# A change to a kernel

A Trainium2 kernel in raw Bass. Each change is traced through the code before it is run; then its result is given, and at the end why.

## The inputs

From the reference program:

~~~python
kernel_name = 'mk_gnn_ffn_d2_gnn_r16_f707b8'
~~~

The reference program's inputs, by name, type and shape:

~~~text
x: float32 [3125, 256]
src: int32 [100000]
dst: int32 [100000]
edge_attr_64: float32 [100000, 64]
L0_gnn_W1: float32 [320, 512]
L0_gnn_b1: float32 [512]
L0_gnn_W2: float32 [512, 256]
L0_gnn_b2: float32 [256]
L0_ffn_gate_w: float32 [256, 16]
L0_ffn_gate_b: float32 [16]
L0_ffn_w1: float32 [16, 256, 512]
L0_ffn_w2: float32 [16, 256, 512]
L0_ffn_w3: float32 [16, 512, 256]
L1_gnn_W: float32 [256, 256]
L1_gnn_b: float32 [256]
L1_ffn_attention_mask: float32 [8, 1, 1, 256]
L1_ffn_wr: float32 [256, 1]
L1_ffn_br: float32 [1]
L1_ffn_w1: float32 [256, 1024]
L1_ffn_b1: float32 [1024]
L1_ffn_w2: float32 [1024, 256]
L1_ffn_b2: float32 [256]
~~~

## The kernel

This version passes the check below. Parts that the changes do not touch are left out, as marked.

~~~python
from contextlib import ExitStack
import concourse.bass as bass
from concourse import mybir
ALU = mybir.AluOpType
ACT = mybir.ActivationFunctionType
AX = mybir.AxisListType
F32 = mybir.dt.float32
BF16 = mybir.dt.bfloat16
F16 = mybir.dt.float16
I32 = mybir.dt.int32
U32 = mybir.dt.uint32
STOP = 9
SPLIT, SC_PRE, SC_L0, SC_MLP, SC_GAP, SC_MOE = 1000, 20, 2, 18, 20, 8
N = 3125
NT = 25
D = 256
NE = 100000
E0 = 782
EL = NE - 127 * E0
EC = 784
GE = 1024
NG = 98
NQ = NG + NT - 1
LASTROW = (NE - GE) // 8
PADS = NG * GE - NE
RA = 8
NX = 16
HID = 512
NS = 64
SC = 1024
NV = 26
VW = NV * 128
NA = NT * 128 * VW
PADNODE = 4095
KEEP = 1561
LNEPS = 1e-5
class Token:
    def __init__(self, sem, val):
        self.sem, self.val = sem, val
class Queues:
    def __init__(self, sems):
        self.sems = sems
        self.count = {e: 0 for e in sems}
        self.todo = {e: [] for e in ("sp", "act", "pool", "dve", "pe")}
        self.dcount = {}
        self.last = {}
    def put(self, eng, fn, *after, sig=True, chain=None):
        if chain is None:
            chain = eng == "dve"
        after = [a for a in after if a is not None]
        if chain and self.count[eng]:
            after.append(Token(self.sems[eng], self.count[eng]))
        if sig:
            self.count[eng] += 1
        self.todo[eng].append((fn, after, (self.sems[eng], 1) if sig else None))
        return Token(self.sems[eng], self.count[eng])
    def ahead(self, eng, fn, *after):
        self.todo[eng].append((fn, list(after), None))
    def dma(self, eng, sem, fn, *after):
        after = [a for a in after if a is not None]
        self.dcount[sem.name] = self.dcount.get(sem.name, 0) + 16
        self.todo[eng].append((fn, after, (sem, 16)))
        self.last[sem.name] = Token(sem, self.dcount[sem.name])
        return self.last[sem.name]
    def dma_if(self, eng, flag, moves, *after):
        toks = []
        for sem, _ in moves:
# ... lines 68 to 70 left out
        def go(e):
            with e.If(flag(e)):
                for sem, start in moves:
                    start(e).then_inc(sem, 16)
            with e.Else():
                for sem, _ in moves:
                    e.sem_inc(sem, 16)
        self.todo[eng].append((go, [a for a in after if a is not None], None))
        return toks
    def landed(self):
        return list(self.last.values())
    def run(self, eng, e):
        seen = {}
        for fn, after, inc in self.todo[eng]:
            for t in after:
                if seen.get(t.sem.name, 0) < t.val:
                    e.wait_ge(t.sem, t.val)
                    seen[t.sem.name] = t.val
            ins = fn(e)
            if inc:
                ins.then_inc(*inc)
def program(nc, x, src, dst, attr, gW1, gb1, gW2, gb2, gate_w, gate_b, ew1, ew2, ew3,
            cW, cb, amask, wr, br, fw1, fb1, fw2, fb2, out):
    ctx = ExitStack()
    with ctx:
        def sb(name, shape, dt=F32):
            return ctx.enter_context(nc.sbuf_tensor(name, shape, dt))
        def sem(name):
            return ctx.enter_context(nc.semaphore(name))
        PS = [ctx.enter_context(nc.psum_tensor(f"ps{i}", [128, 512], F32)) for i in range(8)]
        q = Queues({e: sem("s_" + e) for e in ("act", "pool", "dve", "pe")})
        put, dma = q.put, q.dma
        def V(fn, *after, **k):
            return put("dve", fn, *after, **k)
        def A(fn, *after, **k):
            return put("act", fn, *after, **k)
        def P(fn, *after, **k):
            return put("pe", fn, *after, **k)
        def G(fn, *after, **k):
            return put("pool", fn, *after, **k)
        X = sb("X", [128, NT, D])
        XB = sb("XB", [128, NT, D])
        ident = sb("ident", [128, 128])
        iof = sb("iof", [128, 128])
        iop = sb("iop", [128, 1])
        tri = sb("tri", [128, 128])
        low = sb("low", [128, 128])
        ones = sb("ones", [128, 128])
# ... lines 119 to 123 left out
        b2g = sb("b2g", [128, D])
# ... lines 125 to 137 left out
        st6 = sb("st6", [128, NT, 6])
        mv = sb("mv", [128, NT, 2])
        rs = sb("rs", [128, NT])
        nm = sb("nm", [128, NT])
# ... lines 142 to 144 left out
        HB = 24512
        arena = sb("arena", [128, HB])
        epsc = sb("epsc", [128, 1])
        class Cut:
            def __init__(self, at=0):
                self.at = at
            def __call__(self, shape, dt=F32, parts=128):
# ... lines 152 to 162 left out
                if len(shape) == 2:
                    v = v.rearrange("p (a b) -> p a b", b=shape[1])
                elif len(shape) == 3:
                    v = v.rearrange("p (a b c) -> p a b c", b=shape[1], c=shape[2])
                return v
        xs_d = nc.dram_tensor("xs_scr", [NS * 128, D], F32).ap()
        ys_d = nc.dram_tensor("ys_scr", [NS * 128, D], F32).ap()
        yt_d = nc.dram_tensor("yt_scr", [NT * 128, D], F32).ap()
        a_d = nc.dram_tensor("a_scr", [NA], F16).ap()
        dp_d = nc.dram_tensor("dp_scr", [NG * GE], I32).ap()
        wt_d = nc.dram_tensor("wt_scr", [NT * 128], F32).ap()
        def bc(ap, axis, n):
            v = ap.unsqueeze(axis)
            shape = list(v.shape)
            shape[axis] = n
            return v.broadcast_to(shape)
        s_ld = [sem(f"s_ld{i}") for i in range(8)]
        ca = Cut()
        azero = ca([VW], F16)
        early = ca.at
        dsti, srci, vi, v2, s1, s2 = (ca([EC], I32) for _ in range(6))
        junk = ca([EC], BF16)
# ... lines 185 to 187 left out
        t_azm = G(lambda e: e.memset(azero, 0.0))
        def edges(s_, to, frm):
            k = V(lambda e: e.memset(to[:, EL:EC], PADNODE))
            dma("sp", s_, lambda e: e.dma_start(to[0:127, 0:E0], frm[0:127 * E0].rearrange("(p c) -> p c", c=E0)), k)
            return dma("sp", s_, lambda e: e.dma_start(to[127:128, 0:EL], frm[127 * E0:NE].rearrange("(p c) -> p c", c=EL)))
        t_dst = edges(s_ld[0], dsti, dst)
# ... lines 194 to 203 left out
        for t in range(NT):
            t_az = dma("sp", s_az, lambda e, t=t: e.dma_start(
                a_d[t * 128 * VW:(t + 1) * 128 * VW].rearrange("(p c) -> p c", c=VW), azero), t_azm)
        s_z = sem("s_z")
        azf = arena[:, 0:512]
        for i in range(32):
            t_zero = dma("sp", s_z, lambda e, i=i: e.dma_start(
                xs_d[i * 256:(i + 1) * 256, :].rearrange("(p r) d -> p (r d)", p=128), azf), t_azm)
        for i in range(5):
            t_zero = dma("sp", s_z, lambda e, i=i: e.dma_start(
                yt_d[i * 640:(i + 1) * 640, :].rearrange("(p r) d -> p (r d)", p=128), arena[:, 0:1280]), t_azm)
        t_xz = V(lambda e: e.memset(X[:, NT - 1, :], 0.0))
        t_edges = [t_dst, t_src]
        s_x = sem("s_x")
        dma("act", s_x, lambda e: e.dma_start(X[:, 0:NT - 1, :], x[0:(NT - 1) * 128, :].rearrange("(t p) d -> p t d", p=128)),
            *t_edges)
        t_x = dma("act", s_x, lambda e: e.dma_start(X[0:N - (NT - 1) * 128, NT - 1, :], x[(NT - 1) * 128:N, :]), t_xz)
        row = lambda v: v.rearrange("(a n) -> a n", a=1)
        dma("act", s_ld[2], lambda e: e.dma_start(w1a[:, :], gW1[0:64, :]))
# ... lines 223 to 227 left out
        t_w0 = dma("act", s_ld[2], lambda e: e.dma_start(gb[:, :], row(gate_b).broadcast_to([128, NX])))
# ... lines 229 to 234 left out
        t_w1 = dma("act", s_ld[3], lambda e: e.dma_start(fb2r[:, :], row(fb2).broadcast_to([128, D])))
        def iota(ap, pattern, base=0, cm=0):
            return G(lambda e: e.iota(ap, pattern=pattern, base=base, channel_multiplier=cm,
                                      allow_small_or_imprecise_dtypes=True))
# ... lines 239 to 241 left out
        ios = ca([NT - 1])
# ... lines 243 to 257 left out
        t_io = iota(io64[:, :], [[1, NS]])
        V(lambda e: e.memset(ones[:, :], 1.0))
        V(lambda e: e.memset(epsc[:, :], LNEPS))
        V(lambda e: e.tensor_scalar(ident[:, :], iof[:, :], iop[:, 0:1], None, ALU.is_equal), t_io)
        V(lambda e: e.tensor_scalar(tri[:, :], iof[:, :], iop[:, 0:1], None, ALU.is_gt))
        V(lambda e: e.tensor_scalar(low[:, :], iof[:, :], iop[:, 0:1], None, ALU.is_lt))
        t_cst = V(lambda e: e.tensor_scalar(padc[:, :], iop[:, :], float(N - (NT - 1) * 128), None, ALU.is_ge))
        cur = [keyA, keyB]
        v0 = sb("v0", [128, 1])
        slo = sb("slo", [128, EC], BF16)
        shi = sb("shi", [128, EC], BF16)
        acnt = sb("acnt", [128, EC], F16)
        vidx = sb("vidx", [128, NV], U32)
        def stage(kbit, jbit):
            a, b = cur
            j = 1 << jbit
            if kbit >= 10:
                va = a[:, :].rearrange("p (m two j) -> p m two j", two=2, j=j)
                vb = b[:, :].rearrange("p (m two j) -> p m two j", two=2, j=j)
                V(lambda e: e.tensor_tensor(vb[:, :, 0, :], va[:, :, 0, :], va[:, :, 1, :], ALU.min))
                V(lambda e: e.tensor_tensor(vb[:, :, 1, :], va[:, :, 0, :], va[:, :, 1, :], ALU.max), chain=False)
            else:
                k = 1 << kbit
                va = a[:, :].rearrange("p (g up m two j) -> p g up m two j", up=2, two=2, j=j, m=k // (2 * j))
                vb = b[:, :].rearrange("p (g up m two j) -> p g up m two j", up=2, two=2, j=j, m=k // (2 * j))
                ops = [(0, 0, ALU.min), (0, 1, ALU.max), (1, 0, ALU.max), (1, 1, ALU.min)]
                for i, (up, w, op) in enumerate(ops):
                    V(lambda e, up=up, w=w, op=op: e.tensor_tensor(
                        vb[:, :, up, :, w, :], va[:, :, up, :, 0, :], va[:, :, up, :, 1, :], op), chain=(i == 0))
            cur.reverse()
# ... lines 288 to 293 left out
        V(lambda e: e.tensor_scalar(vi, vi, 7, None, ALU.logical_shift_right))
        V(lambda e: e.scalar_tensor_tensor(key, s1, float(128 * VW), s2, ALU.mult, ALU.add))
        V(lambda e: e.scalar_tensor_tensor(key, v2, float(VW), key, ALU.mult, ALU.add))
        V(lambda e: e.scalar_tensor_tensor(key, vi, 128.0, key, ALU.mult, ALU.add))
        V(lambda e: e.tensor_tensor(v0[:, :], dsti[:, 0:1], iop[:, :], ALU.add), chain=False)
        V(lambda e: e.tensor_copy(slo[:, :], s2))
        t_sk = V(lambda e: e.tensor_copy(shi[:, :], s1))
        def sort_rows(a, b):
            for kbit in range(a, b):
                for jbit in range(kbit - 1, -1, -1):
                    stage(kbit, jbit)
        sort_rows(1, 10)
        cntp = ca([NT - 1])
        sta = ca([NT - 1])
        S = ca([NT])
        hq = ca([NQ])
# ... lines 310 to 314 left out
        qlast = ca([NT], I32)
        r1 = Cut(ca.at)([6, 512])
        Di = ca([GE], I32)
        Df = ca([GE])
        ca([1024])
        drel = ca([NQ, 8], BF16)
        tmp = ca([NQ])
        for h in range(1, NT):
            t = A(lambda e, h=h: e.activation(junk, dsti, ACT.Sign, bias=ios[:, h - 1:h], scale=2.0,
                                              accum_out=cntp[:, h - 1:h]), t_dst, t_io, chain=True)
        t = P(lambda e: e.matmul(PS[3][:, 0:NT - 1], ones[:, :], cntp, start=True, stop=True), t, t_cst)
        V(lambda e: e.tensor_scalar(sta, PS[3][:, 0:NT - 1], -0.5, 64.0 * EC, ALU.mult, ALU.add), t)
        fl = big.rearrange("p a b -> p (a b)")[:, 0:(NT - 1) * (NG - 1)].rearrange("p (a b) -> p a b", b=NG - 1)
        V(lambda e: e.tensor_tensor(fl, bc(sta, 2, NG - 1), bc(iog, 1, NT - 1), ALU.is_ge))
        V(lambda e: e.tensor_reduce(S[:, 1:NT], fl, AX.X, ALU.add))
        V(lambda e: e.memset(S[:, 0:1], 0.0))
        V(lambda e: e.tensor_tensor(S[:, 1:NT], S[:, 1:NT], ioh, ALU.add))
# ... lines 332 to 339 left out
        V(lambda e: e.tensor_reduce(hq, big, AX.X, ALU.add))
        V(lambda e: e.tensor_tensor(tmp, ioq, hq, ALU.subtract))
        t_goff = V(lambda e: e.tensor_scalar(goff, tmp, 128.0, float(LASTROW), ALU.mult, ALU.min))
        V(lambda e: e.tensor_tensor(keep[:, 1:NQ], hq[:, 1:NQ], hq[:, 0:NQ - 1], ALU.is_equal))
        V(lambda e: e.tensor_scalar(qlast[:, 0:NT - 1], S[:, 1:NT], -1.0, None, ALU.add))
        t_ql = V(lambda e: e.memset(qlast[:, NT - 1:NT], NQ - 1))
        sort_rows(10, 11)
        srt, same = cur
        V(lambda e: e.memset(same[:, 0:1], 0.0))
        V(lambda e: e.tensor_tensor(same[:, 1:EC + 1], srt[:, 1:EC + 1], srt[:, 0:EC], ALU.is_equal))
        V(lambda e: e.tensor_tensor_scan(acnt[:, :], same[:, 0:EC], ones[:, 0:1].broadcast_to([128, EC]), 0.0,
                                         ALU.mult, ALU.add))
        aidx = srt[:, 0:EC].bitcast(U32)
        t_idx = V(lambda e: e.scalar_tensor_tensor(aidx, same[:, 1:EC + 1], float(1 << 24), srt[:, 0:EC],
                                                   ALU.mult, ALU.add))
        s_A = [sem(f"s_A{i}") for i in range(4)]
        t_A = [None] * 4
        done = [0]
        def scatter(n):
            for c in range(done[0], min(done[0] + n, E0)):
                t_A[c % 4] = dma("pool", s_A[c % 4], lambda e, c=c: e.indirect_dma_start(
                    a_d.rearrange("(a b) -> a b", b=1), bass.IndirectOffsetOnAxis(ap=aidx[:, c:c + 1], axis=0),
                    acnt[:, c:c + 1], None, bounds_check=NA - 1, oob_is_err=False), t_idx, t_az)
            done[0] = min(done[0] + n, E0)
# ... lines 364 to 366 left out
        for hf in range(2):
            for r in range(4):
                t = P(lambda e, hf=hf, r=r: e.transpose(PS[4 + hf][:, r * NQ:(r + 1) * NQ], Dr[:, 4 * hf + r, :],
                                                        ident[0:NQ, 0:NQ]), t_Df)
            t_dr.append(V(lambda e, hf=hf: e.tensor_copy(
                drel[:, :, 4 * hf:4 * hf + 4], PS[4 + hf][:, 0:4 * NQ].rearrange("p (r q) -> p q r", q=NQ)), t))
        def ln_stats(t, *after):
            V(lambda e: e.bn_stats(st6[:, t, :], X[:, t, :]), *after)
            return V(lambda e: e.bn_aggr(mv[:, t, :], st6[:, t, :]))
        def ln_scale(a, b, after):
            k = A(lambda e: e.activation(rs[:, a:b], mv[:, a:b, 1], ACT.Sqrt, bias=epsc[:, 0:1]), after)
            V(lambda e: e.reciprocal(rs[:, a:b], rs[:, a:b]), k)
            return ln_shift(a, b)
        def ln_shift(a, b):
            return V(lambda e: e.scalar_tensor_tensor(nm[:, a:b], mv[:, a:b, 0], -1.0, rs[:, a:b], ALU.mult, ALU.mult))
        def ln_apply(t, dest, *after):
            return A(lambda e: e.activation(dest, X[:, t, :], ACT.Identity, bias=nm[:, t:t + 1], scale=rs[:, t:t + 1]),
                     *after)
        for t in range(NT):
            k = ln_stats(t, t_x)
        k = ln_scale(0, NT, k)
        t_xh0 = [ln_apply(t, XB[:, t, :], k) for t in range(NT)]
        ring = ca([RA, 512])
        DB = 6
        lo = ca([DB, 8, 65], BF16)
        oh = ca([DB, 128, 8], BF16)
        store = Cut(early)([NQ, 65])
        agg = sb("agg", [128, NT, 65])
        s_ring = [sem(f"s_ring{i}") for i in range(RA)]
# ... lines 396 to 403 left out
        def load_attr(k):
            def go(e):
                r = e.value_load(goff[0:1, k:k + 1], min_val=0, max_val=LASTROW)
                return e.dma_start(ring[:, k % RA, :], attr_v[bass.ds(r, 128), :])
            t_ld[k] = dma("sp", s_ring[k % RA], go, t_goff, t_mm.get(k - RA))
        def split_attr(k):
            s, a = k % DB, k % RA
            on = G if k // 2 % SPLIT == SPLIT - 1 else V
            t_r1[k] = on(lambda e: e.tensor_tensor(r1f[:, s:s + 2, :, :], ringf[:, a:a + 2, :, :], ringb[:, a:a + 2, :, :, 1],
                                                   ALU.subtract), t_ld[k], t_ld[k + 1], t_mm.get(k - DB + 1), *t_dr,
                          chain=False)
        qv = {}
        def note_last(h):
            def go(e):
                qv[h] = e.value_load(qlast[0:1, h:h + 1], min_val=0, max_val=NQ - 1)
            q.ahead("dve", go, t_ql)
# ... lines 420 to 423 left out
        def keep_sum(j):
            if j == 0:
                t_st[j] = V(lambda e: e.tensor_copy(store[:, 0, :], PS[0][:, 0:65]), t_mm[0])
            else:
                t_st[j] = V(lambda e: e.scalar_tensor_tensor(
                    store[:, j, :], store[:, j - 1, :], keep[:, j:j + 1], PS[j % 4][:, 0:65], ALU.mult, ALU.add), t_mm[j],
                    t_st[j - 1], chain=False)
# ... lines 431 to 456 left out
                keep_sum(k - 1)
        keep_sum(NQ - 2)
        keep_sum(NQ - 1)
        t_xb = [G(lambda e, t=t: e.tensor_tensor(X[:, t, :], X[:, t, :], b2g[:, :], ALU.add), t_xh0[t], t_w0)
                for t in range(NT)]
        V(lambda e: e.memset(agg[:, 0, 0:1], 0.0), t_az, t_zero)
        for h in range(NT):
            t_pk = V(lambda e, h=h: e.tensor_copy(agg[:, h, :], store[:, bass.ds(qv[h], 1), :].rearrange("p a b -> p (a b)")),
                     t_st[NQ - 1], chain=(h == 0))
        cn = sb("cn", [128, NT])
        V(lambda e: e.tensor_scalar(cn[:, :], agg[:, :, 64], 1.0, None, ALU.max))
        V(lambda e: e.reciprocal(cn[:, :], cn[:, :]))
        t_agg = V(lambda e: e.tensor_tensor(agg[:, :, 0:64], agg[:, :, 0:64], bc(cn[:, :], 2, 64), ALU.mult))
        t_l0 = t_agg
        ca = Cut()
        CT = ca([2, 3, 512])
        HT = ca([2, 4, 512])
# ... lines 474 to 479 left out
        mlp_end = ca.at
        groups = [list(range(a, min(a + 4, NT))) for a in range(0, NT, 4)]
        t_ct, t_ht, t_tp, t_hmm, t_omm, t_x1, t_xh1, t_lg = {}, {}, {}, {}, {}, {}, {}, {}
# ... lines 483 to 487 left out
            def count(c):
                for r in range(8):
                    t_d[c] = P(lambda e, c=c, r=r: e.matmul(
                        PS[7][:, 0:NT], ohl[:, c % 4, :, r], ohh[:, (c // 2) % 3, 8 * (c % 2) + r, :],
                        start=(c == 0 and r == 0), stop=(c == EC // 8 - 1 and r == 7)),
                        oh_tok[c], t_hh[c // 2], free.get(7), sig=(r == 7))
# ... lines 494 to 514 left out
        def step_bg(n):
            for _ in range(n):
                next(bg, None)
        free = {}
        def turned(bank, tiles, src_of, parts, *after):
            n = 128 * len(tiles)
            for j, t in enumerate(tiles):
                k = P(lambda e, j=j, t=t: e.transpose(PS[bank][0:parts, j * 128:(j + 1) * 128], src_of(t), ident[:, :]),
                      free.get(bank), *after, sig=(j == len(tiles) - 1))
            return k, n
# ... lines 525 to 540 left out
        def hidden(gi):
            g, s = groups[gi], gi % 2
            n = 128 * len(g)
            for c in range(4):
# ... lines 545 to 551 left out
                t_ht[(gi, c)] = A(lambda e, c=c, z=z: e.activation(HT[:, s, c, 0:n], z[:, 0:n], ACT.Relu,
                                                                   bias=b1g[:, c:c + 1]), k, t_omm.get(gi - 2))
                transposes(gi + 1, (c,) if c < 3 else ())
                if c % 2:
                    step_bg(1)
            t_hmm[gi] = k
        def output(gi):
            g, s = groups[gi], gi % 2
            for j, t in enumerate(g):
                z = PS[2 + 3 * (t % 2)][:, 0:256]
                for c in range(4):
                    k = P(lambda e, j=j, c=c, z=z: e.matmul(z, HT[:, s, c, j * 128:(j + 1) * 128], w2g[:, c, :],
                                                            start=(c == 0), stop=(c == 3)), t_ht[(gi, c)],
                          t_x1.get(t - 2), sig=(c == 3))
                t_x1[t] = V(lambda e, t=t, z=z: e.tensor_tensor(X[:, t, :], X[:, t, :], z, ALU.add), k, t_xb[t])
                kk = ln_stats(t)
                if j < 2:
                    gate_turn(gi - 1, j)
            if len(g) < 2:
                gate_turn(gi - 1, 1)
            t_omm[gi] = k
            kk = ln_scale(g[0], g[-1] + 1, kk)
            for t in g:
                t_xh1[t] = ln_apply(t, XB[:, t, :], t_tp[(gi, 2)], kk)
        def gate_turn(gi, c):
            if not 0 <= gi < len(groups):
                return
            g = groups[gi]
            k, n = turned(c, g, lambda t, c=c: XB[:, t, c * 128:(c + 1) * 128], 128, t_xh1[g[-1]])
            free[c] = t_lg[("c", gi, c)] = A(lambda e, c=c, n=n: e.activation(XT1[:, c, 0:n], PS[c][:, 0:n],
                                                                              ACT.Identity), k,
                                             t_lg.get(("m", gi - 1)), t_l0)
# ... lines 584 to 601 left out
        mlp_end = ca.at
        def two_best(gi):
            a, b = groups[gi][0], groups[gi][-1] + 1
            V(lambda e: e.tensor_reduce(sm[:, a:b], lg[:, a:b, :], AX.X, ALU.max))
            k = V(lambda e: e.tensor_tensor(ex[:, a:b, :], lg[:, a:b, :], bc(sm[:, a:b], 2, NX), ALU.subtract))
            k = A(lambda e: e.activation(ex[:, a:b, :], ex[:, a:b, :], ACT.Exp), k)
            V(lambda e: e.tensor_reduce(sm[:, a:b], ex[:, a:b, :], AX.X, ALU.add), k)
            V(lambda e: e.reciprocal(sm[:, a:b], sm[:, a:b]))
            V(lambda e: e.tensor_tensor(ex[:, a:b, :], ex[:, a:b, :], bc(sm[:, a:b], 2, NX), ALU.mult))
            for t in range(a, b):
                V(lambda e, t=t: e.max(mx[:, t, :], ex[:, t, :]), chain=(t == a))
            for t in range(a, b):
                V(lambda e, t=t: e.max_index(mi[:, t, :], mx[:, t, :], ex[:, t, :]), chain=(t == a))
        transposes(0, (0, 1, 2))
        for gi in range(len(groups) + 2):
# ... lines 617 to 629 left out
        s_out = sem("s_out")
        def finish(tok):
            dma("sp", s_out, lambda e: e.dma_start(out[0:(NT - 1) * 128, :].rearrange("(t p) d -> p t d", p=128),
                                                   X[:, 0:NT - 1, :]), tok)
            return dma("sp", s_out, lambda e: e.dma_start(out[(NT - 1) * 128:N, :], X[0:N - (NT - 1) * 128, NT - 1, :]), tok)
        def stages_after():
# ... lines 636 to 638 left out
            M = ca([NT * 2, NX])
# ... lines 640 to 705 left out
            NW = 3
            starts = [0, 22, 43]
            def sl(i):
                return starts[i % NW] + i // NW
# ... lines 710 to 727 left out
            def loads(i):
                s, m = i % NW, sl(i)
                def fresh(e):
                    return e.value_load(newx[0:1, m:m + 1], min_val=0, max_val=1)
                def w(v, W, n):
                    def go(e):
                        r = e.value_load(ei[0:1, m:m + 1], min_val=0, max_val=NX - 1)
                        return e.dma_start(W[:, s, :, :], v[:, bass.ds(r * n, n), :])
                    return go
                a, b = q.dma_if("sp", fresh, [(s_w[0][s], w(v1, W1, 2)), (s_w[1][s], w(v2, W2, 2))],
                                t_ei, t_slot, tB.get(i - NW))
                c, = q.dma_if("sp", fresh, [(s_w[2][s], w(v3, W3, 4))], tD.get(i - NW))
                t_wl[i] = (a, b, c)
            def load_x(i):
                t_xl[i] = dma("sp", s_xs[i % 4], lambda e: e.dma_start(xsb[:, i % 4, :], xs_d[sl(i) * 128:(sl(i) + 1) * 128, :]),
                              t_sc, tA.get(i - 4))
            def stA(i):
                for c in range(2):
                    tA[i] = P(lambda e, c=c: e.transpose(PS[4][:, c * 128:(c + 1) * 128],
                                                         xsb[:, i % 4, c * 128:(c + 1) * 128], ident[:, :]),
                              t_xl[i], tx.get(i - 1), sig=(c == 1))
                tx[i] = A(lambda e: e.activation(xT[:, i % 2, :], PS[4][:, 0:256], ACT.Identity), tA[i], tB.get(i - 2))
# ... lines 750 to 764 left out
            def stD(i):
                s = i % NW
                for c in range(4):
                    tD[i] = P(lambda e, c=c: e.matmul(PS[6][:, 0:256], hid[:, i % 2, c * 128:(c + 1) * 128], W3[:, s, c, :],
                                                      start=(c == 0), stop=(c == 3)), thid[i], t_wl[i][2],
                              tyb.get(i - 1), sig=(c == 3))
                tyb[i] = V(lambda e: e.tensor_copy(yb[:, i % 4, :], PS[6][:, 0:256]), tD[i], tst.get(i - 4))
                tst[i] = dma("sp", s_yb[i % 4], lambda e: e.dma_start(ys_d[sl(i) * 128:(sl(i) + 1) * 128, :], yb[:, i % 4, :]),
                             tyb[i])
            s_yb = [sem(f"s_yb{i}") for i in range(4)]
            for i in range(min(NW, NS)):
                loads(i)
            for i in range(4):
                load_x(i)
            stA(0)
            for i in range(NS + 1):
# ... lines 781 to 786 left out
                if i:
                    stD(i - 1)
                    if i - 1 + NW < NS:
                        loads(i - 1 + NW)
                scatter(SC_MOE)
            scatter(E0)
            ca = Cut(0)
            dv = ca([128])
            vrow = ca([128])
            vall = ca([NV])
            vc = ca([NV, 128], BF16)
            ca = Cut(0)
            CT2 = ca([2, 2, 512])
            yv = ca([NV, D])
            yr = ca([NV, D])
            yl = ca([NV, D], BF16)
            RG = 16
            gr = Cut(ca.at)([RG, D])
            NAB = 3
            ab = ca([NAB, VW], F16)
            cw = ca
            yhb = yv.bitcast(BF16).rearrange("p j (f two) -> p j f two", two=2)
            yrb = yr.bitcast(BF16).rearrange("p j (f two) -> p j f two", two=2)
            s_g = [sem(f"s_g{i}") for i in range(RG)]
            s_yt = [sem(f"s_yt{i}") for i in range(len(groups))]
            s_yv = [sem(f"s_yv{i}") for i in range(NV)]
            s_ab = [sem(f"s_ab{i}") for i in range(NAB)]
            t_g, t_c2, t_yt, t_yv, t_yr, t_yl, t_ab, t_ap, t_ev = ({} for _ in range(9))
            def fetch(a):
                t_g[a] = dma("pool", s_g[a % RG], lambda e: e.indirect_dma_start(
                    gr[:, a % RG, :], None, ys_d, bass.IndirectOffsetOnAxis(ap=gidx[:, a:a + 1], axis=0)),
                    tst[NS - 1], tst[NS - 2], tst[NS - 3], tst[NS - 4], t_c2.get(a - RG), tD[NS - 1])
            t_v = G(lambda e: e.iota(vall, pattern=[[128, NV]], base=0, channel_multiplier=1,
                                     allow_small_or_imprecise_dtypes=True), tD[NS - 1])
            for a in range(RG):
                fetch(a)
            k = V(lambda e: e.tensor_scalar(dv, ident[:, :], v0[:, 0:1], None, ALU.mult), tD[NS - 1])
            k = P(lambda e: e.matmul(PS[6][:, 0:128], ones[:, :], dv, start=True, stop=True), k, tyb[NS - 1])
            V(lambda e: e.tensor_copy(vrow, PS[6][:, 0:128]), k)
            V(lambda e: e.tensor_tensor(vc, bc(vall, 2, 128), bc(vrow, 1, NV), ALU.is_ge), t_v)
            V(lambda e: e.tensor_reduce(dv[:, 0:NV], vc, AX.X, ALU.add))
            V(lambda e: e.tensor_scalar(dv[:, 0:NV], dv[:, 0:NV], 1.0, None, ALU.max))
            V(lambda e: e.tensor_tensor(vall, vall, dv[:, 0:NV], ALU.subtract))
            t_vidx = V(lambda e: e.tensor_scalar(vidx[:, :], vall, 1.0, float(N - 1), ALU.add, ALU.min))
            def combine(gi):
                a, b = groups[gi][0], groups[gi][-1] + 1
                for t in range(a, b):
                    for j in range(2):
                        i = 2 * t + j
                        t_c2[i] = V(lambda e, t=t, j=j, i=i: e.scalar_tensor_tensor(
                            X[:, t, :], gr[:, i % RG, :], top[:, t, j:j + 1], X[:, t, :], ALU.mult, ALU.add), t_g[i])
                        if i + RG < NT * 2:
                            fetch(i + RG)
                    kk = ln_stats(t)
                k = A(lambda e: e.activation(rs[:, a:b], mv[:, a:b, 1], ACT.Sqrt, bias=epsc[:, 0:1]), kk)
                V(lambda e: e.reciprocal(rs[:, a:b], rs[:, a:b]), k)
                V(lambda e: e.tensor_tensor(rs[:, a:b], rs[:, a:b], dinv[:, a:b], ALU.mult), sorted_tok["dinv"])
                kx = ln_shift(a, b)
                for t in range(a, b):
                    kk = ln_apply(t, XB[:, t, :], t_sc, kx)
                    t_yt[gi] = dma("sp", s_yt[gi], lambda e, t=t: e.dma_start(yt_d[t * 128:(t + 1) * 128, :], XB[:, t, :]), kk)
            v_of = [[j for j in range(NV) if min(j, NT - 1) in g] for g in groups]
            def rows(gi):
                for j in v_of[gi]:
                    t_yv[j] = dma("pool", s_yv[j], lambda e, j=j: e.indirect_dma_start(
                        yv[:, j, :], None, yt_d, bass.IndirectOffsetOnAxis(ap=vidx[:, j:j + 1], axis=0)),
                        t_yt[gi], t_yt.get(gi - 1), t_vidx)
            def split_rows(gi):
                for j in v_of[gi]:
                    t_yr[j] = V(lambda e, j=j: e.tensor_tensor(yr[:, j, :], yv[:, j, :], yhb[:, j, :, 1], ALU.subtract), t_yv[j])
                    t_yl[j] = V(lambda e, j=j: e.tensor_tensor(yl[:, j, :], yr[:, j, :], yrb[:, j, :, 1], ALU.subtract))
            for gi in range(len(groups) + 3):
                if gi < len(groups):
                    combine(gi)
                if 2 <= gi < len(groups) + 2:
                    rows(gi - 2)
                if gi > 2:
                    split_rows(gi - 3)
            def load_a(t):
                t_ab[t] = dma("sp", s_ab[t % NAB], lambda e: e.dma_start(
                    ab[:, t % NAB, :], a_d[t * 128 * VW:(t + 1) * 128 * VW].rearrange("(p c) -> p c", c=VW)),
                    *t_A, t_c2[NT * 2 - 1], t_ap.get(t - NAB))
            def apply(t):
                z = PS[5 + t % 2][:, 0:256]
                for j in range(NV):
                    lhs = ab[:, t % NAB, j * 128:(j + 1) * 128]
                    for i, (rhs, tok) in enumerate(((yhb[:, j, :, 1], t_yv[j]), (yrb[:, j, :, 1], t_yr[j]),
                                                    (yl[:, j, :], t_yl[j]))):
                        last_ = j == NV - 1 and i == 2
                        t_ap[t] = P(lambda e, lhs=lhs, rhs=rhs, z=z, i=i, j=j, last_=last_: e.matmul(
                            z, lhs, rhs, start=(i + j == 0), stop=last_), t_ab[t], tok, t_ev.get(t - 2), sig=last_)
                t_ev[t] = V(lambda e: e.tensor_tensor(XB[:, t, :], XB[:, t, :], z, ALU.add), t_ap[t], t_yt[t // 4])
                if t + NAB < NT:
                    load_a(t + NAB)
            for t in range(NAB):
                load_a(t)
            ca = Cut(2048)
            XT3 = ca([2, 2, 512])
            HT3 = ca([8, 512])
# ... lines 886 to 922 left out
            def turn3(gi):
                g, s = groups[gi], gi % 2
                n = 128 * len(g)
                for c in range(2):
                    for j, t in enumerate(g):
                        kk = P(lambda e, c=c, j=j, t=t: e.transpose(PS[c][:, j * 128:(j + 1) * 128],
                                                                    XB[:, t, c * 128:(c + 1) * 128], ident[:, :]),
                               t_k3[gi], t_c1[(len(groups) - 1, c)], t_xt.get((gi - 1, c)), sig=(j == len(g) - 1))
                    t_xt[(gi, c)] = A(lambda e, c=c: e.activation(XT3[:, s, c, 0:n], PS[c][:, 0:n], ACT.Identity), kk,
                                      t_hm.get(gi - 2))
# ... lines 933 to 981 left out
            def rank(t):
                if t:
                    V(lambda e: e.tensor_scalar(junk2[:, 0:t * 128], wrf[:, 0:t * 128], wm[:, t:t + 1], 0.0, ALU.is_ge, ALU.add,
                                                accum_out=ra[:, 0, t:t + 1]), k)
                V(lambda e: e.tensor_scalar(junk2[:, t * 128:NT * 128], wrf[:, t * 128:NT * 128], wm[:, t:t + 1], 0.0,
                                            ALU.is_gt, ALU.add, accum_out=ra[:, 1, t:t + 1]), k)
                V(lambda e: e.scalar_tensor_tensor(junk2[:, 0:128], wrow[:, t, :], wm[:, t:t + 1], low[:, :], ALU.is_equal,
                                                   ALU.mult, accum_out=ra[:, 2, t:t + 1]))
# ... lines 990 to 992 left out
            def settle(gi):
                g = groups[gi]
                for t in g:
                    kk = V(lambda e, t=t: e.scalar_tensor_tensor(X[:, t, :], XB[:, t, :], wsel[:, t:t + 1], X[:, t, :],
                                                                 ALU.mult, ALU.add), t_k3[gi])
                full = [t for t in g if t < NT - 1]
                if full:
                    dma("sp", s_out, lambda e: e.dma_start(
                        out[full[0] * 128:(full[-1] + 1) * 128, :].rearrange("(t p) d -> p t d", p=128),
                        X[:, full[0]:full[-1] + 1, :]), kk)
                if NT - 1 in g:
                    dma("sp", s_out, lambda e: e.dma_start(out[(NT - 1) * 128:N, :], X[0:N - (NT - 1) * 128, NT - 1, :]), kk)
# ... lines 1005 to 1024 left out
        def _(e):
            q.run("sp", e)
            for t in q.landed():
                e.wait_ge(t.sem, t.val)
        @block.gpsimd
        def _(e):
            q.run("pool", e)
        @block.scalar
        def _(e):
            q.run("act", e)
        @block.vector
        def _(e):
            q.run("dve", e)
        @block.tensor
        def _(e):
            q.run("pe", e)
_INS = ["x", "src", "dst", "edge_attr_64", "L0_gnn_W1", "L0_gnn_b1", "L0_gnn_W2", "L0_gnn_b2", "L0_ffn_gate_w",
        "L0_ffn_gate_b", "L0_ffn_w1", "L0_ffn_w2", "L0_ffn_w3", "L1_gnn_W", "L1_gnn_b", "L1_ffn_attention_mask",
        "L1_ffn_wr", "L1_ffn_br", "L1_ffn_w1", "L1_ffn_b1", "L1_ffn_w2", "L1_ffn_b2"]
_OUTS = [((3125, 256), "float32")]
def kernel(**inputs):
# ... lines 1046 to 1051 left out
    for name in _INS:
        a = _np.ascontiguousarray(inputs[name])
        arrays[f"in_{name}_dram"] = a
        args.append(nc.dram_tensor(f"in_{name}_dram", a.shape, _mybir.dt.from_np(a.dtype), kind="ExternalInput").ap())
    for i, (shape, dtype) in enumerate(_OUTS):
        args.append(nc.dram_tensor(f"out_{i}_dram", shape, _mybir.dt.from_np(_np.dtype(dtype)), kind="ExternalOutput").ap())
# ... lines 1058 to 1061 left out
~~~

## The check

Each version is built for the chip and then run in the instruction-level simulator with its race detector on. The run must end, and the outputs must be finite and agree with the reference within bounds. A version can fail by a data race, a semaphore race, a deadlock, NaN or inf, wrong values, a read of memory that it has not written, or a refusal by the build. The simulator fills memory that was never written with NaN and refuses most reads of bytes that still belong to an earlier tile. The race detector takes semaphore waits and drains, with what follows from them, as order. Queue order serves between TensorE's matmuls and transposes, except in the row-tile case below; on another engine it does not order a compute instruction's write after an earlier compute instruction's read, whatever the distance. It also counts as data races, when nothing orders them, two engines on one PSUM bank and 32-partition quadrant, reads included; two matmuls from different row tiles of one tiling mode into one bank and quadrant; and two Pool instructions in which different Q7 cores both read or both write the same 16 partitions, the cores being counted from each operand's start partition. A wait on an engine's compute instruction covers its earlier compute instructions. Most reads of SBUF or PSUM bytes last written under another tensor's name are refused, padding included.

## Change 1, to the kernel above

~~~diff
--- before.py
+++ after.py
@@ -32,6 +32,7 @@
 VW = NV * 128
 NA = NT * 128 * VW
 PADNODE = 4095
+YS = 1024.0
 KEEP = 1561
 LNEPS = 1e-5
 class Token:
@@ -167,7 +168,6 @@
                 return v
         xs_d = nc.dram_tensor("xs_scr", [NS * 128, D], F32).ap()
         ys_d = nc.dram_tensor("ys_scr", [NS * 128, D], F32).ap()
-        yt_d = nc.dram_tensor("yt_scr", [NT * 128, D], F32).ap()
         a_d = nc.dram_tensor("a_scr", [NA], F16).ap()
         dp_d = nc.dram_tensor("dp_scr", [NG * GE], I32).ap()
         wt_d = nc.dram_tensor("wt_scr", [NT * 128], F32).ap()
@@ -209,9 +209,6 @@
         for i in range(32):
             t_zero = dma("sp", s_z, lambda e, i=i: e.dma_start(
                 xs_d[i * 256:(i + 1) * 256, :].rearrange("(p r) d -> p (r d)", p=128), azf), t_azm)
-        for i in range(5):
-            t_zero = dma("sp", s_z, lambda e, i=i: e.dma_start(
-                yt_d[i * 640:(i + 1) * 640, :].rearrange("(p r) d -> p (r d)", p=128), arena[:, 0:1280]), t_azm)
         t_xz = V(lambda e: e.memset(X[:, NT - 1, :], 0.0))
         t_edges = [t_dst, t_src]
         s_x = sem("s_x")
@@ -262,12 +259,23 @@
         V(lambda e: e.tensor_scalar(tri[:, :], iof[:, :], iop[:, 0:1], None, ALU.is_gt))
         V(lambda e: e.tensor_scalar(low[:, :], iof[:, :], iop[:, 0:1], None, ALU.is_lt))
         t_cst = V(lambda e: e.tensor_scalar(padc[:, :], iop[:, :], float(N - (NT - 1) * 128), None, ALU.is_ge))
+        def ln_stats(t, *after):
+            V(lambda e: e.bn_stats(st6[:, t, :], X[:, t, :]), *after)
+            return V(lambda e: e.bn_aggr(mv[:, t, :], st6[:, t, :]))
+        def ln_scale(a, b, after):
+            k = A(lambda e: e.activation(rs[:, a:b], mv[:, a:b, 1], ACT.Sqrt, bias=epsc[:, 0:1]), after)
+            V(lambda e: e.reciprocal(rs[:, a:b], rs[:, a:b]), k)
+            return ln_shift(a, b)
+        def ln_shift(a, b):
+            return V(lambda e: e.scalar_tensor_tensor(nm[:, a:b], mv[:, a:b, 0], -1.0, rs[:, a:b], ALU.mult, ALU.mult))
+        def ln_apply(t, dest, *after):
+            return A(lambda e: e.activation(dest, X[:, t, :], ACT.Identity, bias=nm[:, t:t + 1], scale=rs[:, t:t + 1]),
+                     *after)
         cur = [keyA, keyB]
         v0 = sb("v0", [128, 1])
         slo = sb("slo", [128, EC], BF16)
         shi = sb("shi", [128, EC], BF16)
         acnt = sb("acnt", [128, EC], F16)
-        vidx = sb("vidx", [128, NV], U32)
         def stage(kbit, jbit):
             a, b = cur
             j = 1 << jbit
@@ -298,12 +306,21 @@
         V(lambda e: e.tensor_tensor(v0[:, :], dsti[:, 0:1], iop[:, :], ALU.add), chain=False)
         V(lambda e: e.tensor_copy(slo[:, :], s2))
         t_sk = V(lambda e: e.tensor_copy(shi[:, :], s1))
+        cntp = ca([NT - 1])
+        for h in range(1, NT):
+            t_cnt = A(lambda e, h=h: e.activation(junk, dsti, ACT.Sign, bias=ios[:, h - 1:h], scale=2.0,
+                                              accum_out=cntp[:, h - 1:h]), t_dst, t_io, chain=True)
+        t_s1 = [A(lambda e, t=t: e.activation(XB[:, t, :], X[:, t, :], ACT.Identity, scale=1.0 / D,
+                                              accum_out=mv[:, t, 0:1]), t_x) for t in range(NT)]
         def sort_rows(a, b):
             for kbit in range(a, b):
                 for jbit in range(kbit - 1, -1, -1):
                     stage(kbit, jbit)
-        sort_rows(1, 10)
-        cntp = ca([NT - 1])
+        sort_rows(1, 9)
+        k = V(lambda e: e.tensor_scalar(nm[:, :], mv[:, :, 0], -1.0, None, ALU.mult), t_s1[NT - 1])
+        t_s2 = [A(lambda e, t=t: e.activation(XB[:, t, :], X[:, t, :], ACT.Square, bias=nm[:, t:t + 1],
+                                              accum_out=mv[:, t, 1:2]), k, t_s1[t]) for t in range(NT)]
+        sort_rows(9, 10)
         sta = ca([NT - 1])
         S = ca([NT])
         hq = ca([NQ])
@@ -319,10 +336,7 @@
         ca([1024])
         drel = ca([NQ, 8], BF16)
         tmp = ca([NQ])
-        for h in range(1, NT):
-            t = A(lambda e, h=h: e.activation(junk, dsti, ACT.Sign, bias=ios[:, h - 1:h], scale=2.0,
-                                              accum_out=cntp[:, h - 1:h]), t_dst, t_io, chain=True)
-        t = P(lambda e: e.matmul(PS[3][:, 0:NT - 1], ones[:, :], cntp, start=True, stop=True), t, t_cst)
+        t = P(lambda e: e.matmul(PS[3][:, 0:NT - 1], ones[:, :], cntp, start=True, stop=True), t_cnt, t_cst)
         V(lambda e: e.tensor_scalar(sta, PS[3][:, 0:NT - 1], -0.5, 64.0 * EC, ALU.mult, ALU.add), t)
         fl = big.rearrange("p a b -> p (a b)")[:, 0:(NT - 1) * (NG - 1)].rearrange("p (a b) -> p a b", b=NG - 1)
         V(lambda e: e.tensor_tensor(fl, bc(sta, 2, NG - 1), bc(iog, 1, NT - 1), ALU.is_ge))
@@ -344,6 +358,10 @@
         V(lambda e: e.tensor_scalar(qlast[:, 0:NT - 1], S[:, 1:NT], -1.0, None, ALU.add))
         t_ql = V(lambda e: e.memset(qlast[:, NT - 1:NT], NQ - 1))
         sort_rows(10, 11)
+        k = A(lambda e: e.activation(rs[:, :], mv[:, :, 1], ACT.Sqrt, bias=epsc[:, 0:1], scale=1.0 / D), t_s2[NT - 1])
+        V(lambda e: e.reciprocal(rs[:, :], rs[:, :]), k)
+        k = V(lambda e: e.tensor_tensor(nm[:, :], nm[:, :], rs[:, :], ALU.mult))
+        t_xh0 = [ln_apply(t, XB[:, t, :], k) for t in range(NT)]
         srt, same = cur
         V(lambda e: e.memset(same[:, 0:1], 0.0))
         V(lambda e: e.tensor_tensor(same[:, 1:EC + 1], srt[:, 1:EC + 1], srt[:, 0:EC], ALU.is_equal))
@@ -370,22 +388,6 @@
                                                         ident[0:NQ, 0:NQ]), t_Df)
             t_dr.append(V(lambda e, hf=hf: e.tensor_copy(
                 drel[:, :, 4 * hf:4 * hf + 4], PS[4 + hf][:, 0:4 * NQ].rearrange("p (r q) -> p q r", q=NQ)), t))
-        def ln_stats(t, *after):
-            V(lambda e: e.bn_stats(st6[:, t, :], X[:, t, :]), *after)
-            return V(lambda e: e.bn_aggr(mv[:, t, :], st6[:, t, :]))
-        def ln_scale(a, b, after):
-            k = A(lambda e: e.activation(rs[:, a:b], mv[:, a:b, 1], ACT.Sqrt, bias=epsc[:, 0:1]), after)
-            V(lambda e: e.reciprocal(rs[:, a:b], rs[:, a:b]), k)
-            return ln_shift(a, b)
-        def ln_shift(a, b):
-            return V(lambda e: e.scalar_tensor_tensor(nm[:, a:b], mv[:, a:b, 0], -1.0, rs[:, a:b], ALU.mult, ALU.mult))
-        def ln_apply(t, dest, *after):
-            return A(lambda e: e.activation(dest, X[:, t, :], ACT.Identity, bias=nm[:, t:t + 1], scale=rs[:, t:t + 1]),
-                     *after)
-        for t in range(NT):
-            k = ln_stats(t, t_x)
-        k = ln_scale(0, NT, k)
-        t_xh0 = [ln_apply(t, XB[:, t, :], k) for t in range(NT)]
         ring = ca([RA, 512])
         DB = 6
         lo = ca([DB, 8, 65], BF16)
@@ -457,8 +459,7 @@
                 keep_sum(k - 1)
         keep_sum(NQ - 2)
         keep_sum(NQ - 1)
-        t_xb = [G(lambda e, t=t: e.tensor_tensor(X[:, t, :], X[:, t, :], b2g[:, :], ALU.add), t_xh0[t], t_w0)
-                for t in range(NT)]
+        t_xb = {}
         V(lambda e: e.memset(agg[:, 0, 0:1], 0.0), t_az, t_zero)
         for h in range(NT):
             t_pk = V(lambda e, h=h: e.tensor_copy(agg[:, h, :], store[:, bass.ds(qv[h], 1), :].rearrange("p a b -> p (a b)")),
@@ -557,6 +558,8 @@
             t_hmm[gi] = k
         def output(gi):
             g, s = groups[gi], gi % 2
+            for t in g:
+                t_xb[t] = V(lambda e, t=t: e.tensor_tensor(X[:, t, :], X[:, t, :], b2g[:, :], ALU.add), t_xh0[t], t_w0)
             for j, t in enumerate(g):
                 z = PS[2 + 3 * (t % 2)][:, 0:256]
                 for c in range(4):
@@ -772,6 +775,38 @@
                 tst[i] = dma("sp", s_yb[i % 4], lambda e: e.dma_start(ys_d[sl(i) * 128:(sl(i) + 1) * 128, :], yb[:, i % 4, :]),
                              tyb[i])
             s_yb = [sem(f"s_yb{i}") for i in range(4)]
+            SEL = HB - 270 - NV * 128
+            assert mlp_end + 3 * 2048 + 1024 <= SEL
+            ca = Cut(SEL)
+            sel = ca([NV * 2, 128], F16)
+            vall = ca([NV])
+            dv = ca([128])
+            vc = Cut(SEL)([NV, 128], BF16)
+            t_v = G(lambda e: e.iota(vall, pattern=[[128, NV]], base=0, channel_multiplier=1,
+                                     allow_small_or_imprecise_dtypes=True), t_slot)
+            k = V(lambda e: e.tensor_scalar(dv, ident[:, :], v0[:, 0:1], None, ALU.mult), t_slot)
+            k = P(lambda e: e.matmul(PS[5][:, 0:128], ones[:, :], dv, start=True, stop=True), k, t_x1[NT - 1])
+            V(lambda e: e.tensor_tensor(vc, bc(vall, 2, 128), bc(PS[5][:, 0:128], 1, NV), ALU.is_ge), t_v, k)
+            V(lambda e: e.tensor_reduce(dv[:, 0:NV], vc, AX.X, ALU.add))
+            V(lambda e: e.tensor_scalar(dv[:, 0:NV], dv[:, 0:NV], 1.0, None, ALU.max))
+            V(lambda e: e.tensor_tensor(vall, vall, dv[:, 0:NV], ALU.subtract))
+            V(lambda e: e.tensor_scalar(vall, vall, 1.0, float(N - 1), ALU.add, ALU.min))
+            t_dg, t_dr2, t_sel = {}, {}, {}
+            def pick_rows(i):
+                j = i - 6
+                if 0 <= j < NV:
+                    for o in range(2):
+                        t_sel[j] = V(lambda e, j=j, o=o: e.tensor_scalar(
+                            sel[:, 2 * j + o, :], PS[5 + 2 * (j % 2)][:, 0:128], 128.0 * (j - o), iop[:, 0:1],
+                            ALU.subtract, ALU.is_equal), t_dr2[j])
+                j = i - 5
+                if 0 <= j < NV:
+                    t_dr2[j] = P(lambda e, j=j: e.matmul(PS[5 + 2 * (j % 2)][:, 0:128], ones[:, :], dv, start=True, stop=True),
+                                 t_dg[j], t_sel.get(j - 2), t_cw)
+                j = i - 4
+                if 0 <= j < NV:
+                    t_dg[j] = V(lambda e, j=j: e.tensor_scalar(dv, ident[:, :], vall[:, j:j + 1], None, ALU.mult),
+                                t_dr2.get(j - 1))
             for i in range(min(NW, NS)):
                 loads(i)
             for i in range(4):
@@ -788,46 +823,29 @@
                     stD(i - 1)
                     if i - 1 + NW < NS:
                         loads(i - 1 + NW)
+                pick_rows(i)
                 scatter(SC_MOE)
             scatter(E0)
             ca = Cut(0)
-            dv = ca([128])
-            vrow = ca([128])
-            vall = ca([NV])
-            vc = ca([NV, 128], BF16)
-            ca = Cut(0)
             CT2 = ca([2, 2, 512])
-            yv = ca([NV, D])
-            yr = ca([NV, D])
-            yl = ca([NV, D], BF16)
+            yv = ca([NV, 512], F16)
             RG = 16
             gr = Cut(ca.at)([RG, D])
             NAB = 3
             ab = ca([NAB, VW], F16)
-            cw = ca
-            yhb = yv.bitcast(BF16).rearrange("p j (f two) -> p j f two", two=2)
-            yrb = yr.bitcast(BF16).rearrange("p j (f two) -> p j f two", two=2)
+            cw = Cut(ca.at)
+            ca(([818]))
+            yhl = ca([NT, 512], F16)
+            assert ca.at <= SEL
             s_g = [sem(f"s_g{i}") for i in range(RG)]
-            s_yt = [sem(f"s_yt{i}") for i in range(len(groups))]
-            s_yv = [sem(f"s_yv{i}") for i in range(NV)]
             s_ab = [sem(f"s_ab{i}") for i in range(NAB)]
-            t_g, t_c2, t_yt, t_yv, t_yr, t_yl, t_ab, t_ap, t_ev = ({} for _ in range(9))
+            t_g, t_c2, t_yh, t_yl, t_yz, t_yv, t_ab, t_ap, t_ev = ({} for _ in range(9))
             def fetch(a):
                 t_g[a] = dma("pool", s_g[a % RG], lambda e: e.indirect_dma_start(
                     gr[:, a % RG, :], None, ys_d, bass.IndirectOffsetOnAxis(ap=gidx[:, a:a + 1], axis=0)),
                     tst[NS - 1], tst[NS - 2], tst[NS - 3], tst[NS - 4], t_c2.get(a - RG), tD[NS - 1])
-            t_v = G(lambda e: e.iota(vall, pattern=[[128, NV]], base=0, channel_multiplier=1,
-                                     allow_small_or_imprecise_dtypes=True), tD[NS - 1])
             for a in range(RG):
                 fetch(a)
-            k = V(lambda e: e.tensor_scalar(dv, ident[:, :], v0[:, 0:1], None, ALU.mult), tD[NS - 1])
-            k = P(lambda e: e.matmul(PS[6][:, 0:128], ones[:, :], dv, start=True, stop=True), k, tyb[NS - 1])
-            V(lambda e: e.tensor_copy(vrow, PS[6][:, 0:128]), k)
-            V(lambda e: e.tensor_tensor(vc, bc(vall, 2, 128), bc(vrow, 1, NV), ALU.is_ge), t_v)
-            V(lambda e: e.tensor_reduce(dv[:, 0:NV], vc, AX.X, ALU.add))
-            V(lambda e: e.tensor_scalar(dv[:, 0:NV], dv[:, 0:NV], 1.0, None, ALU.max))
-            V(lambda e: e.tensor_tensor(vall, vall, dv[:, 0:NV], ALU.subtract))
-            t_vidx = V(lambda e: e.tensor_scalar(vidx[:, :], vall, 1.0, float(N - 1), ALU.add, ALU.min))
             def combine(gi):
                 a, b = groups[gi][0], groups[gi][-1] + 1
                 for t in range(a, b):
@@ -844,24 +862,28 @@
                 kx = ln_shift(a, b)
                 for t in range(a, b):
                     kk = ln_apply(t, XB[:, t, :], t_sc, kx)
-                    t_yt[gi] = dma("sp", s_yt[gi], lambda e, t=t: e.dma_start(yt_d[t * 128:(t + 1) * 128, :], XB[:, t, :]), kk)
+                    t_yh[t] = A(lambda e, t=t: e.activation(yhl[:, t, 0:256], XB[:, t, :], ACT.Identity, scale=YS), kk, tD[NS - 1],
+                                chain=True)
+                    t_yl[t] = V(lambda e, t=t: e.scalar_tensor_tensor(yhl[:, t, 256:512], XB[:, t, :], YS, yhl[:, t, 0:256],
+                                                                      ALU.mult, ALU.subtract), t_yh[t])
+            def rows(j):
+                z = PS[3 + j % 2]
+                src_ = [o for o in range(2) if 0 <= j - o < NT]
+                for o in src_:
+                    t_yz[j] = P(lambda e, o=o: e.matmul(z[:, :], sel[:, 2 * j + o, :], yhl[:, j - o, :], start=(o == src_[0]),
+                                                        stop=(o == src_[-1])), t_sel[j], t_yl[j - o], t_yv.get(j - 2),
+                                tyb[NS - 1], sig=(o == src_[-1]))
+                if j % 2:
+                    t_yv[j] = A(lambda e: e.activation(yv[:, j, :], z[:, :], ACT.Identity), t_yz[j], tD[NS - 1])
+                else:
+                    t_yv[j] = V(lambda e: e.tensor_copy(yv[:, j, :], z[:, :]), t_yz[j], tD[NS - 1])
             v_of = [[j for j in range(NV) if min(j, NT - 1) in g] for g in groups]
-            def rows(gi):
-                for j in v_of[gi]:
-                    t_yv[j] = dma("pool", s_yv[j], lambda e, j=j: e.indirect_dma_start(
-                        yv[:, j, :], None, yt_d, bass.IndirectOffsetOnAxis(ap=vidx[:, j:j + 1], axis=0)),
-                        t_yt[gi], t_yt.get(gi - 1), t_vidx)
-            def split_rows(gi):
-                for j in v_of[gi]:
-                    t_yr[j] = V(lambda e, j=j: e.tensor_tensor(yr[:, j, :], yv[:, j, :], yhb[:, j, :, 1], ALU.subtract), t_yv[j])
-                    t_yl[j] = V(lambda e, j=j: e.tensor_tensor(yl[:, j, :], yr[:, j, :], yrb[:, j, :, 1], ALU.subtract))
-            for gi in range(len(groups) + 3):
+            for gi in range(len(groups) + 1):
                 if gi < len(groups):
                     combine(gi)
-                if 2 <= gi < len(groups) + 2:
-                    rows(gi - 2)
-                if gi > 2:
-                    split_rows(gi - 3)
+                if gi:
+                    for j in v_of[gi - 1]:
+                        rows(j)
             def load_a(t):
                 t_ab[t] = dma("sp", s_ab[t % NAB], lambda e: e.dma_start(
                     ab[:, t % NAB, :], a_d[t * 128 * VW:(t + 1) * 128 * VW].rearrange("(p c) -> p c", c=VW)),
@@ -870,12 +892,13 @@
                 z = PS[5 + t % 2][:, 0:256]
                 for j in range(NV):
                     lhs = ab[:, t % NAB, j * 128:(j + 1) * 128]
-                    for i, (rhs, tok) in enumerate(((yhb[:, j, :, 1], t_yv[j]), (yrb[:, j, :, 1], t_yr[j]),
-                                                    (yl[:, j, :], t_yl[j]))):
-                        last_ = j == NV - 1 and i == 2
-                        t_ap[t] = P(lambda e, lhs=lhs, rhs=rhs, z=z, i=i, j=j, last_=last_: e.matmul(
-                            z, lhs, rhs, start=(i + j == 0), stop=last_), t_ab[t], tok, t_ev.get(t - 2), sig=last_)
-                t_ev[t] = V(lambda e: e.tensor_tensor(XB[:, t, :], XB[:, t, :], z, ALU.add), t_ap[t], t_yt[t // 4])
+                    for i in range(2):
+                        last_ = j == NV - 1 and i == 1
+                        t_ap[t] = P(lambda e, lhs=lhs, z=z, i=i, j=j, last_=last_: e.matmul(
+                            z, lhs, yv[:, j, i * 256:(i + 1) * 256], start=(i + j == 0), stop=last_), t_ab[t], t_yv[j],
+                            t_ev.get(t - 2), sig=last_)
+                t_ev[t] = V(lambda e: e.scalar_tensor_tensor(XB[:, t, :], z, 1.0 / YS, XB[:, t, :], ALU.mult, ALU.add), t_ap[t],
+                            t_yl[t])
                 if t + NAB < NT:
                     load_a(t + NAB)
             for t in range(NAB):
~~~

### Trace

1. The diff in order.
 - `YS` is added. `yt_d`, its zero fill on `s_z` and `vidx` go.
 - The `ln_*` helpers move up.
 - `cntp` and the Sign loop move ahead of the sort. `t_s1` and `t_s2` use ScalarE sums into `mv`, with `XB` as dump. The sort is cut at 9. `rs`, `nm` and `t_xh0` follow `sort_rows(10, 11)`.
 - `t_xb` moves from Pool to VectorE, inside `output`.
 - `SEL` and `sel` are new in the arena, and `vall`, `dv`, `vc` are now cut there from `SEL` on; `pick_rows` uses PS[5] and PS[7].
 - `yv` becomes F16, `yhl` is new, `cw` becomes its own Cut.
 - `rows` becomes matmuls in PS[3] and PS[4]; `apply` uses two F16 parts.

2. Sort and removed fill. `sort_rows(1, 9)`, `(9, 10)`, `(10, 11)` run the same stages, so `cur` ends with the same parity. The inserted `nm` op keeps the default chain and waits for every earlier VectorE count. `t_zero` becomes 32*16 = 512 on `s_z`, and its token carries that number. `cntp` is still cut directly before `sta`. The matmul waits `t_cnt`, `t_cst`. Closed.

3. Early LayerNorm: do `t_s1` and `t_s2` race? `t_s1` waits `t_x`, whose value 32 covers both X loads, the second ordered after `t_xz`, so the pad rows hold zero. For t=0, 12, 24 it writes XB[t] and `mv[:, t, 0:1]` = sum(x/256). `nm` waits `t_s1[24]`, which covers earlier ScalarE work. `t_s2` waits `nm` and `t_s1[t]`, so both writes of XB[t] are ordered, and the bias is ready. It writes `mv[:, t, 1:2]` = sum((x-mean)^2). Sqrt takes scale 1/256 and bias `epsc`, whose memset precedes `nm` on VectorE. The product into `nm` comes after the reciprocal that waited Sqrt, which waited `t_s2[24]`; so the bias reads are over. `t_xh0` waits that product, after the last Square write to XB. Mean and variance equal the bn pair. Whether an unseen line placed scratch in XB is not shown; XB is a named tensor and the printed lines use it so nowhere. Closed on printed lines.

4. `t_xb` on VectorE. Each waits `t_xh0[t]` and `t_w0`, then `t_x1[t]` adds z with the chain. In `output(0)` tiles 0..3, in `output(6)` tile 24: each once, before use. Does `ln_scale` then overwrite `nm` or `rs` that `t_xh0` still reads? VectorE waited `t_xh0` for the same tiles first, and the ScalarE Sqrt into `rs` waits `kk` behind it. Closed.

5. Arena sums, in 4-byte words. SEL = 24512-270-3328 = 20914. `sel` is 52*128 halves = 3328 words to 24242, `vall` to 24268, `dv` to 24396, below 24512. `vc` takes 1664 words over `sel`'s bytes, and is reduced on chained VectorE before the first `sel` write. Low side: CT2 2048, `yv` 6656 to 8704, `ab` 4992 to 13696, 818 to 14514, `yhl` 6400 to 20914: exactly SEL, so the assert holds unless the partly unseen `__call__` rounds. `gr` runs 8704..12800 under `ab`; `load_a` waits the last `t_c2`. The old `cw` began at 23680, with 832 words left; now 818 are reserved. What `cw` cuts is left out, as are the waits on its fill and whether later `Cut(2048)` buffers cross 13696. The other old buffers in 2048..23680 were live until `apply` ended. This stays a residual risk.

6. The index setup. The iota on Pool waits `t_slot`; the matmul to PS[5] waits `dv` and `t_x1[24]`, covering the last z reads of PS[5] at t=23. `vc` has one PSUM input, legal, and waits `t_v` and `k`. The later write of `dv` by the reduce follows that wait on the PE read. Closed.

7. `pick_rows` by hand. i=4: `t_dg[0]`. i=5: matmul 0 into PS[5] waits `t_dg[0]` and `t_cw`; then `t_dg[1]` waits `t_dr2[0]`, protecting `dv`. PS[5]'s earlier read by `vc` is behind `t_dg[0]` on VectorE. i=6: `sel` 0 waits matmul 0, while matmul 1 goes to PS[7]. i=7: `sel` 1 reads PS[7], and matmul 2 reuses PS[5] behind `t_sel[0]`. i=18: `sel` 12, matmul 13, `dg` 14. i=31: `sel` 25; the loop ends at 64. No cycle: each wait names an earlier iteration. On the printed lines the prior owner of PS[7] is `count`; `t_cw` is defined out of view, and `stB`'s banks are unseen. The printed stages A and D take 4 and 6.

8. Are two tiles enough? Slot 128j+p loses count-1, at most 127, so the node lies in tile j or j-1. For j=0, `v0` is at least m, so count is at most s+1 and the node is not negative. For j=25 the slots 3200..3327 give at least 3073, capped at 3124: tile 24, which is o=1. `src_` is [0], [0,1], [1] at j=0, 12, 25. The one-hot compares integers below 4096 after an fp32 matmul with one nonzero term. Closed.

9. NaN through zero weights? The matmul now reads the pad rows of tile 24. X there starts at zero; `gr` rows come from `ys_d`, stored for all 64 slots, and `xs_d` was zeroed. `dinv` for a pad node is unseen, but `turn3` already passes those XB rows onward. LayerNorm of 256 values is at most 16 in magnitude, so with `dinv` at most one, 16*1024 = 16384 stays below the F16 limit. High plus residual keeps about 22 bits, and the division by YS is in `t_ev`. Values hold.

10. Producer waits. `t_yh` is chained behind `ln_apply`; `t_yl` waits `t_yh`; `t_ev` waits `t_yl`, so XB's readers are done. `rows` waits `t_sel[j]`, `t_yl[j-o]`, `t_yv[j-2]` and `tyb[63]`. Could `yv` or `yhl` land on `yb` while a store still reads it? `t_c2` waits `t_g`, and `fetch` waits the last four `tst`; both writes come after that. PS[4]'s reads by `tx` precede `tB` and `tD`. `rows(j)` runs after `combine` of its group, so `t_yl[j-o]` exists. `apply`'s PS[5] comes after `t_sel` through `rows` on PE. F16 meets F16 in the matmul; bank width is 512 fp32 = 2 KiB.

11. Weighing. No fault appears on the printed lines. The riskiest new access is `yv`/`yhl` over MoE buffers, closed by `fetch` waiting `tst` and `t_c2` waiting `t_g`. What remains rests on unseen lines: `cw` at 13696, the banks of `stB`, and `t_cw`. The expectation is that it passes; a data race would be the next most likely result.

Verdict before the run: it passes the check (chance of passing: 75 in 100).

### Result

The version passed the check.

## Why change 1 passed

A near version failed with a data race:

~~~text
RaceCondition: Single-core race (core 0)
WRITE(arena) without proper synchronization with prior op READ(arena) which is PE instruction #4220, but this WRITE is only synchronized with PE instructions through #4219.
Prior Instruction I-19754 :  PE Matmult wait:S[s_dve]>=1013 out=[dt.float32@ps5_set:[[512, 128], [1, 128]]] in=[dt.float32@arena_set+24268:[[24512, 128], [1, 128]], dt.float32@ones_set:[[128, 128], [1, 128]]] start_tensor_calc=True stop_tensor_calc=True tile_size=(128, 128) tile_position=(0, 0)  update:S[s_pe]++1
[cut]
~~~

From that version to this one:

~~~diff
--- before.py
+++ after.py
@@ -794,12 +794,5 @@
             t_dg, t_dr2, t_sel = {}, {}, {}
             def pick_rows(i):
-                j = i - 4
-                if 0 <= j < NV:
-                    t_dg[j] = V(lambda e, j=j: e.tensor_scalar(dv, ident[:, :], vall[:, j:j + 1], None, ALU.mult), t_dr2.get(j - 1))
-                j -= 1
-                if 0 <= j < NV:
-                    t_dr2[j] = P(lambda e, j=j: e.matmul(PS[5 + 2 * (j % 2)][:, 0:128], ones[:, :], dv, start=True, stop=True),
-                                 t_dg[j], t_sel.get(j - 2), t_cw)
-                j -= 1
+                j = i - 6
                 if 0 <= j < NV:
                     for o in range(2):
@@ -807,4 +800,12 @@
                             sel[:, 2 * j + o, :], PS[5 + 2 * (j % 2)][:, 0:128], 128.0 * (j - o), iop[:, 0:1],
                             ALU.subtract, ALU.is_equal), t_dr2[j])
+                j = i - 5
+                if 0 <= j < NV:
+                    t_dr2[j] = P(lambda e, j=j: e.matmul(PS[5 + 2 * (j % 2)][:, 0:128], ones[:, :], dv, start=True, stop=True),
+                                 t_dg[j], t_sel.get(j - 2), t_cw)
+                j = i - 4
+                if 0 <= j < NV:
+                    t_dg[j] = V(lambda e, j=j: e.tensor_scalar(dv, ident[:, :], vall[:, j:j + 1], None, ALU.mult),
+                                t_dr2.get(j - 1))
             for i in range(min(NW, NS)):
                 loads(i)
~~~

The most fragile place is `dv`. One buffer carries the diagonal for all 26 index tiles, VectorE rewrites it each trip and TensorE reads it. What guards it is `t_dr2.get(j - 1)` on `t_dg[j]`, and that look-up runs while the program is being listed. `put` drops a `None`, so the guard exists only if `t_dr2[j - 1]` is already filled.

In the passing order the matmul for `i - 5` is queued before the diagonal for `i - 4`. At i=5 `t_dr2[0]` exists and `t_dg[1]` waits for it.

The near version queued `t_dg[i - 4]` first. At i=5 `t_dr2.get(0)` gave `None`, and `t_dg[1]` kept only its VectorE chain. The message shows this: a matmul into `ps5_set` reads `arena_set+24268`, exactly where `dv` starts, and the write is ordered only through #4219, not #4220. The pair is likely `t_dr2[0]` and `t_dg[1]`; the message does not name the write. The deciding rule is in the code (`get`, then `put` dropping `None`). The Trainium skill's architecture page adds that engines run in parallel and synchronise only through semaphores. On a chip, not run, the matmul could read the next tile's diagonal.

The other three look-ups hold in both orders: `t_dg[j]`, `t_sel.get(j - 2)` and `t_dr2[j]` were filled one trip earlier.

The trace in hindsight. The forecast was right. Step 7 decided it: it ran i=4 and i=5 in queue order and found `t_dg[1]` waiting `t_dr2[0]`, "protecting `dv`", the wait that the near version loses. Step 5's offsets recount: 24242, 24268, 24396, and 20914 for the end of `yhl`; 24268 also stands in the message. One sentence of step 7 is false: "each wait names an earlier iteration". The wait of `t_dg[i - 4]` names `t_dr2[i - 5]`, which is listed in the same iteration, just before it, as the step's own i=5 shows; that is why the order inside one trip decides. There is still no cycle, because every wait names an entry listed earlier.

Step 5 left open the cuts of `cw` and later buffers, step 7 the banks of `stB` and `t_cw`, step 9 `dinv` for pad nodes, step 3 other users of `XB`. All rested on left-out lines; the pass settles them for the simulator only. Step 10 did not name the earlier users of PS[3].

To carry over. When a software-pipelined loop takes its waits from a dictionary with `.get`, check for each wait that the producer's entry is filled earlier in listing order, for the first trips by hand. A consumer queued ahead of it silently gets no wait.
